# A change to a kernel

A Trainium2 kernel in raw Bass. Each change is traced through the code before it is run; then its result is given, and at the end why.

## The inputs

From the reference program:

~~~python
kernel_name = 'mk_decoder_preln_d1_seqx_r4_af5c03'
~~~

The reference program's inputs, by name, type and shape:

~~~text
x: float32 [8, 256, 512]
ctx_2048: float32 [8, 256, 512]
L0_attn_Wq: float32 [512, 512]
L0_attn_Wkv: float32 [512, 512]
L0_attn_Wo: float32 [512, 512]
L0_attn_bo: float32 [512]
L0_xattn_ssm_kernel: float32 [32, 512]
L0_xattn_D: float32 [32]
L0_ffn_gate_w: float32 [64, 512]
L0_ffn_e_bias: float32 [64]
L0_ffn_w1: float32 [64, 256, 512]
L0_ffn_w2: float32 [64, 512, 256]
L0_ffn_shared_up_w: float32 [1024, 512]
L0_ffn_shared_down_w: float32 [512, 1024]
~~~

## The kernel

This version passes the check below. Parts that the changes do not touch are left out, as marked.

~~~python
import numpy as np
from contextlib import ExitStack
import concourse.bass as bass
from concourse import mybir
P = 128
B, S, D = 8, 256, 512
T = B * S
NT = T // P
DC = D // P
H, KVH, HD = 16, 8, 32
NEG = -1e9
WIN, GLOB = 128, 64
PAIRS = B // 2
QK = D + D // 2
QB = 3
SH, SD = 32, 8
NPAIR = 36
E, K, NG, TKG, CAP, I = 64, 6, 8, 4, 128, 256
SHD = 1024
ROWS = T + P
XW = D + E
EPS = 1e-5
TILES3 = list(range(1, NT, 2)) + list(range(0, NT, 2))
NBANK = 8
class Fills:
    def __init__(self, before, names, times=1):
        self.before, self.at, per = list(before), {}, [0] * NBANK
        for name, bank in names:
            assert name not in self.at, name
            self.at[name] = (bank, per[bank])
            per[bank] += 1
        self.per = per
        self.after = [a + times * b for a, b in zip(before, per)]
    def bank(self, name):
        return self.at[name][0]
    def free(self, name, i=0):
        bank, n = self.at[name]
        return (self.before[bank] + n + 1) + i * self.per[bank]
    def drained(self, name, i=0):
        return self.free(name, i) + 1
    def all_drained(self, bank):
        return self.after[bank] + 1
    def filled(self, name, i=0):
        bank, n = self.at[name]
        return (self.before[bank] + n + 1) + i * self.per[bank]
def program(nc, a, out):
    f32, u32 = mybir.dt.float32, mybir.dt.uint32
    ALU, ACT, AX = mybir.AluOpType, mybir.ActivationFunctionType, mybir.AxisListType
    V, G, A, TE = nc.vector, nc.gpsimd, nc.scalar, nc.tensor
    ds = bass.ds
    toep = nc.dram_tensor("toeplitz_rows", (SH, P + D), f32, kind="Internal").ap()
    xrows = nc.dram_tensor("token_rows", (ROWS, XW), f32, kind="Internal").ap()
    ctx = ExitStack()
    with ctx:
        def sb(name, shape, dt=f32):
            return ctx.enter_context(nc.sbuf_tensor(name, shape, dt))
        def sem(name):
            return ctx.enter_context(nc.semaphore(name))
        X = sb("residual", [P, NT, D])
        QT2 = sb("features_T", [P, DC, T])
        x3T = QT2
        ident = sb("ident", [P, P])
# ... lines 63 to 69 left out
        zeros = sb("zeros", [P, D])
# ... lines 71 to 78 left out
        AREA = 34400
        arena = sb("arena", [P, AREA])
        place = [0]
        def carve(shape, at=None, rows=P):
            n = int(np.prod(shape))
            if at is not None:
                place[0] = at
            v = arena[0:rows, place[0]:place[0] + n]
            place[0] += n
            assert place[0] <= AREA, place[0]
            if len(shape) > 1:
                names = "abcde"[:len(shape)]
                v = v.rearrange(f"p ({' '.join(names)}) -> p {' '.join(names)}",
                                **{c: s for c, s in zip(names, shape)})
            return v
# ... lines 94 to 107 left out
        pT = carve([KVH, QB, P])
# ... lines 109 to 123 left out
        NTR = 4
# ... lines 125 to 133 left out
        NW, AHEAD = 8, 6
# ... lines 135 to 140 left out
        NX = 4
        x3 = carve([NX, D], at=0)
        W = carve([NT, E], at=9216)
# ... lines 144 to 162 left out
        UE, NY = 8, 4
        GROUP = 2 * UE
        LINKS = GROUP + 1
# ... lines 166 to 176 left out
        ps = ctx.enter_context(nc.psum_tensor("ps", [P, NBANK, 512], f32))
# ... lines 178 to 207 left out
        conv_used = [sem(f"head_slot{k}_products_taken") for k in range(NTR)]
# ... lines 209 to 237 left out
        def rot(*fills):
            for f in fills:
                names.append((f, turn[0] % NBANK))
                turn[0] += 1
        def scores(b, c):
            rot(*[("s", b, c, g) for g in range(4)])
        def prepared_fills(part):
            rot(*{"xT": [("xT", u) for u in range(4)],
                  "qk": [(f, m) for m in range(3) for f in "qk"],
                  "kqT": [(f, m) for m in range(3) for f in ("kT", "qT")]}[part])
        def pair_fills(more):
# ... lines 249 to 266 left out
            rot(*[("pT", 1, 0, q) for q in range(QB)])
            rot(*[("pT", 1, 1, q) for q in range(QB)])
            if more:
                prepared_fills("kqT")
# ... lines 271 to 277 left out
        names = []
        pair_fills(True)
        FA = Fills(FA0.after, names, PAIRS - 1)
        names = []
        pair_fills(False)
        FA1 = Fills(FA.after, names)
        FQ = Fills(FA1.after, [(("x2T", t), 4 + t % 4) for t in range(NT)])
        names = [(("o", t), 4 * (t % 2) + t // 2 % 4) for t in sorted(range(NT), key=lambda t: t % 2)]
        names += [(("x3T", t), 4 + k % 4) for k, t in enumerate(TILES3)]
        names += [(("logit", 0), 2), (("logit", 1), 3)]
        names += [(("selT", q), 4 + q) for q in range(2)] + [(("idxT",), 7)]
        FC = Fills(FQ.after, names)
# ... lines 290 to 293 left out
        FS = Fills(FC.after, names)
        FE = Fills(FS.after, [(("xgT", s), s % 2) for s in range(UE)] + [(("h", s), 2 + s % 2) for s in range(UE)]
# ... lines 296 to 299 left out
        def _(sp):
            sp.dma_start(X[:, 0:4, :], a["x"][0:4 * P, :].rearrange("(t p) d -> p t d", p=P)).then_inc(x_loaded, 16)
            def load(dst, name, s):
                sp.dma_start(dst, a[name]).then_inc(s, 16)
# ... lines 304 to 310 left out
            load(dcol[:], "skip", small_loaded)
            for s in (*empt, *conv_used, *conv_filled, *y_filled, *y_ready, hsq_ready, tile_ready):
                sp.sem_inc(s, 1)
            sp.sem_inc(scatter_landed, 5)
# ... lines 315 to 321 left out
            sp.wait_ge(consts_ready, 1)
            sp.dma_start(out[T:ROWS, :], zeros[:]).then_inc(zero_written, 16)
            sp.dma_start(xrows[T:ROWS, 0:D], zeros[:]).then_inc(zero_written, 16)
            sp.dma_start(xrows[T:ROWS, D:XW], zeros[:, 0:E]).then_inc(zero_written, 16)
            sp.wait_ge(pad_ready, 1)
            sp.dma_start(toep[:], kpad[:]).then_inc(toep_written, 16)
            sp.wait_ge(full[FA1.bank(("vmid",))], FA1.filled(("vmid",)))
            sp.wait_ge(toep_written, 16)
            toep_v = bass.AP(toep.tensor, 1, [[P + D, SH], [1, P], [1, D]])
            with sp.Fori(0, SH // NTR) as i:
                for s in range(NTR):
                    sp.wait_ge(conv_filled[s], i + 1)
# ... lines 334 to 343 left out
            def load_expert(s, i):
                sp.dma_start(wring[s], a["wexp"][ds((i * UE + s) * P, P), :]).then_inc(wexp_loaded[s], 16)
# ... lines 346 to 359 left out
        def _(pool):
            G.memset(ident[:], 0.0)
            G.memset(minus_half[:], -0.5)
            G.memset(zeros[:], 0.0)
            G.memset(kpad[:, 0:P], 0.0)
            G.iota(tile_rows[:], [[P, NT // 4]], base=T // 4, channel_multiplier=1, allow_small_or_imprecise_dtypes=True)
            G.drain()
            G.affine_select(out=ident[:], in_=ident[:], compare_op=ALU.not_equal, fill=1.0, base=0,
                            pattern=[[-1, P]], channel_multiplier=1).then_inc(consts_ready, 1)
            def ln1_rstd(i):
                pool.wait_ge(stats_ready, i + 1)
                G.tensor_tensor(rstd1[:], rstd1[:], minus_half[:, 0:4], ALU.pow).then_inc(rstd_ready, 1)
            def add_bias(i):
                pool.wait_ge(xln_ready, i * 4 + 4)
                G.tensor_tensor(X[:, ds(i * 4, 4), :], X[:, ds(i * 4, 4), :],
                                bo.unsqueeze(1).broadcast_to((P, 4, D)), ALU.add).then_inc(bo_added, 1)
            def rotate(F, n):
                for m in range(3):
                    for f in "kq":
                        pool.wait_ge(empt[F.bank((f, m))], F.drained((f, m), n))
                    G.tensor_tensor(roped[:, m, :], by_cos[:, m, :], by_sin[:, m, :], ALU.add).then_inc(rope_ready, 1)
            def softmax(b, c, i):
                pool.wait_ge(inverse_ready, i * 4 + (2 * b + c + 1))
                for q in range(QB):
                    e = prob[:, b, 4 * c:4 * c + 4, q, :]
                    G.tensor_tensor(e, e, rinv[:, b, 4 * c:4 * c + 4, q:q + 1].broadcast_to((P, 4, P)), ALU.mult)\
                     .then_inc(prob_ready, 1)
            def attention(F, n, i, more):
                softmax(0, 0, i)
                if more:
                    ln1_rstd(i + 1)
                softmax(0, 1, i)
                softmax(1, 0, i)
                softmax(1, 1, i)
                if more:
                    rotate(F, n)
                    add_bias(i + 1)
# ... lines 397 to 400 left out
            pool.wait_ge(consts_ready, 1)
            one_hot = [ident[:, 32 * k:32 * k + B].unsqueeze(2).broadcast_to((P, B, 64)) for k in range(4)]
            G.tensor_tensor(pick, one_hot[0], one_hot[1], ALU.add)
            for k in (2, 3):
# ... lines 405 to 408 left out
            with pool.Fori(0, PAIRS - 1) as i:
                attention(FA, i, i, True)
            attention(FA1, 0, PAIRS - 1, False)
            def pair_products(s, i):
# ... lines 413 to 417 left out
                M = DC * B
# ... lines 419 to 428 left out
            def half_sums(s, i):
                pool.wait_ge(conv_used[s], i + 2)
                pv = prodb[:, s % 2, 2 * B:, :, :].rearrange("p m j k -> p (m j) k")
                G.tensor_tensor(halfsum[:, s % 2].rearrange("p m j k -> p (m j) k"), pv[:, :, 0:4], pv[:, :, 4:8],
                                ALU.add).then_inc(half_ready, 1)
# ... lines 434 to 436 left out
            G.tensor_tensor(rstd[:], rstd[:], minus_half[:], ALU.pow).then_inc(rstd2_ready, 1)
            last = SH // NTR - 1
            with pool.Fori(0, last) as i:
                for s in range(NTR):
# ... lines 441 to 446 left out
            for t in range(0, NT, 2):
                pool.wait_ge(empt[FC.bank(("o", t))], FC.drained(("o", t)))
                G.tensor_tensor(X[:, t, :], X[:, t, :], oeven[:, t // 2, :], ALU.add).then_inc(even_added, 1)
            for half in range(2):
# ... lines 451 to 453 left out
            pool.wait_ge(sel_ready, 1)
            G.iota(rev, [[-1, T // 2]], base=T // 2, channel_multiplier=0, allow_small_or_imprecise_dtypes=True)
            G.iota(slotno, [[1, P]], base=0, channel_multiplier=0, allow_small_or_imprecise_dtypes=True)\
             .then_inc(rev_ready, 1)
            for c in range(2):
# ... lines 459 to 467 left out
            def gather(s):
                pool.indirect_dma_start(xg[:, s, :], None, xrows, bass.IndirectOffsetOnAxis(ap=idxg[:, s:s + 1], axis=0))\
                    .then_inc(xg_loaded[s], 16)
            def scatter(s, i, before):
                pool.wait_ge(y_ready[s % NY], i * (UE // NY) + (s // NY + 2))
                if before is not None:
                    pool.wait_ge(added, before)
                    pool.sem_inc(scatter_landed, 1)
                pool.indirect_dma_start(out, bass.IndirectOffsetOnAxis(ap=idxs[:, s % NY:s % NY + 1], axis=0),
                                        ysb[:, s % NY, :], None, compute_op=ALU.add).then_inc(added, 16)
                if before is not None:
                    pool.wait_ge(scatter_begun, i * UE + s)
                G.tensor_tensor(begun_mark[:], minus_half[:, 0:1], minus_half[:, 0:1], ALU.mult).then_inc(scatter_begun, 1)
            def scatter_tiles(j):
                pool.wait_ge(tile_ready, j + 2)
                pool.wait_ge(added, j * (16 * LINKS) + 16 * (GROUP - 1))
                pool.sem_inc(scatter_landed, 1)
                pool.indirect_dma_start(out.rearrange("(r g) d -> r (g d)", g=2),
                                        bass.IndirectOffsetOnAxis(ap=idxt[:, 0:1], axis=0),
                                        ytile.rearrange("p g d -> p (g d)"), None, compute_op=ALU.add)\
                    .then_inc(added, 16)
# ... lines 489 to 494 left out
            def group(j, more):
                for r in range(GROUP):
                    n = r + 1
                    if n == GROUP - 1:
                        scatter_tiles(j)
                    if n < GROUP:
                        scatter(n % UE, j * 2 + n // UE, j * (16 * LINKS) + 16 * (n if n < GROUP - 1 else n + 1))
                    elif more:
                        scatter(0, j * 2 + 2, j * (16 * LINKS) + 16 * LINKS)
                    if more or r < UE:
                        gather(r % UE)
            with pool.Fori(0, last) as j:
                group(j, True)
            group(last, False)
        @block.scalar
        def _(act):
            def load(dst, name, s):
                act.dma_start(dst, a[name]).then_inc(s, 16)
            def evacuate(fills, name, i, dst, src, scale=None):
                bank = fills.bank(name)
                act.wait_ge(full[bank], fills.filled(name, i))
                kw = {} if scale is None else {"scale": scale}
                A.activation(dst, src, ACT.Copy, **kw).then_inc(empt[bank], 1)
            def quad(bank, rows=P):
                return ps[0:rows, bank, :].rearrange("p (c t) -> p c t", c=4)
            def exps(b, c, i):
                for k in range(4 * c, 4 * c + 4):
                    act.wait_ge(max_ready, i * 16 + (8 * b + k + 1))
                    for q in range(QB):
                        ins = A.activation(prob[:, b, k, q, :], prob[:, b, k, q, :], ACT.Exp,
                                           bias=negmax[:, b, k, q:q + 1], scale=1.0,
                                           accum_out=rowsum[:, b, k, q:q + 1])
                    ins.then_inc(exp_ready, 1)
            def probs_T(F, n, b, c):
                for q in (0, 2):
                    name = ("pT", b, c, q)
                    evacuate(F, name, n, pT[:, 4 * c:4 * c + 4, q, :], quad(F.bank(name)))
            def by_token(o):
                return o.rearrange("p r (q t) -> p r q t", t=64)
            def by_block(bank):
                return ps[:, bank, 0:QB * P].rearrange("p (q r t) -> p r q t", q=QB, r=2)
            def attended(F, n, b):
                name = ("pv", b, 0)
                evacuate(F, name, n, by_token(oT[:, 0:2, b * QB * 64:(b + 1) * QB * 64]), by_block(F.bank(name)))
            def gate_exps(i):
                act.wait_ge(asum_ready, i + 1)
                A.activation(edec, asum, ACT.Exp, scale=-1.0).then_inc(edec_ready, 1)
            def tokens_T(F, n):
                for u in range(4):
                    name = ("xT", u)
                    src = quad(F.bank(name))
                    if u == 2:
                        act.wait_ge(full[F.bank(name)], F.filled(name, n))
                        A.activation(xlnT[:, :, 1, 64:P], src[:, :, 0:64], ACT.Copy)
                        A.activation(xlnT[:, :, 1, 0:64], src[:, :, 64:P], ACT.Copy).then_inc(empt[F.bank(name)], 1)
                    else:
                        evacuate(F, name, n, xlnT[:, :, {0: 0, 1: 2, 3: 3}[u], :], src)
            def middle_v(F, n):
                bank = F.bank(("vmid",))
                act.wait_ge(full[bank], F.filled(("vmid",), n))
                for b in range(2):
                    for q in (1, 2):
                        ins = A.activation(vkey[0:64, b, q, :], ps[64 * b:64 * b + 64, bank, 0:D // 2], ACT.Copy)
                ins.then_inc(empt[bank], 1)
            def qk_T(F, n):
                bank = F.bank(("kT", 0))
                act.wait_ge(full[bank], F.filled(("kT", 0), n))
                A.activation(kT[:, :, :, 0:64], ps[:, bank, 0:2 * P].rearrange("p (c b t) -> p b c t", c=2, b=2),
                             ACT.Copy).then_inc(empt[bank], 1)
                for m in range(3):
                    evacuate(F, ("qT", m), n, qT[:, m, :, :, :].rearrange("p n k t -> p k n t"),
                             quad(F.bank(("qT", m))).rearrange("p k (n t) -> p k n t", n=2))
# ... lines 567 to 589 left out
            with act.Fori(0, PAIRS - 1) as i:
                attention(FA, i, i, True)
            attention(FA1, 0, PAIRS - 1, False)
            for t in range(NT):
                name = ("x2T", t)
                evacuate(FQ, name, 0, QT2[:, :, t * P:(t + 1) * P], quad(FQ.bank(name)))
            load(suT, "suT", ffnw_loaded)
            load(sdT, "sdT", ffnw_loaded)
# ... lines 598 to 601 left out
            qv = QT2[:].rearrange("p l (b s) -> p (l b) s", b=B)
            with act.Fori(0, SH // NTR) as i:
                for s in range(NTR):
                    h = i * NTR + s
                    act.wait_ge(conv_used[s], i + 1)
                    A.activation(qx[:, s, :, :], qv[:, :, ds(h * SD, SD)], ACT.Copy).then_inc(qx_ready, 1)
            for t in range(0, NT, 2):
                evacuate(FC, ("o", t), 0, oeven[:, t // 2, :], ps[:, FC.bank(("o", t)), :])
            for t in TILES3:
                name = ("x3T", t)
                evacuate(FC, name, 0, x3T[:, :, t * P:(t + 1) * P], quad(FC.bank(name)))
            for k in range(2):
                act.wait_ge(full[2 + k], FC.filled(("logit", k)))
                A.activation(t1[:, 8 * k:8 * k + 8, :], ps[:, 2 + k, :].rearrange("p (t e) -> p t e", e=E),
                             ACT.Exp, scale=-1.0).then_inc(empt[2 + k], 1)
# ... lines 617 to 643 left out
        def _(dve):
            def heads(v):
                return v.rearrange("p (h d) -> p h d", d=HD)
            def scores_out(F, n, b, c):
                for g in range(4 + 1):
# ... lines 649 to 656 left out
                    if g:
                        dve.wait_ge(empt[F.bank(("s", b, c, g - 1))], F.drained(("s", b, c, g - 1), n))
                        V.tensor_reduce(negmax[:, b, 4 * c + g - 1, :], prob[:, b, 4 * c + g - 1, :, :],
                                        axis=AX.X, op=ALU.max, negate=True).then_inc(max_ready, 1)
            def probs_T(F, n, b, c):
                name = ("pT", b, c, 1)
                bank = F.bank(name)
                dve.wait_ge(full[bank], F.filled(name, n))
                V.tensor_copy(pT[:, 4 * c:4 * c + 4, 1, :], ps[:, bank, :].rearrange("p (g t) -> p g t", g=4))\
                 .then_inc(empt[bank], 1)
            def inverse_sums(b, c, i):
                dve.wait_ge(exp_ready, i * 16 + (2 * b + c + 1) * 4)
                V.reciprocal(rinv[:, b, 4 * c:4 * c + 4, :], rowsum[:, b, 4 * c:4 * c + 4, :]).then_inc(inverse_ready, 1)
            def attended(F, n, b):
                name = ("pv", b, 1)
                bank = F.bank(name)
                dve.wait_ge(full[bank], F.filled(name, n))
                V.tensor_copy(oT[:, 2:4, b * QB * 64:(b + 1) * QB * 64].rearrange("p r (q t) -> p r q t", t=64),
                              ps[:, bank, 0:QB * P].rearrange("p (q r t) -> p r q t", q=QB, r=2))\
                 .then_inc(empt[bank], 1)
            def token_sums(F, n, i):
                for u in range(4):
                    dve.wait_ge(empt[F.bank(("xT", u))], F.drained(("xT", u), n))
                V.tensor_reduce(xsum[:, ds(i, 1), :, :].rearrange("p i c u -> p (i c u)"),
                                xlnT.rearrange("p c u t -> p (c u) t"), axis=AX.X, op=ALU.add)
            def add_token_sums():
                V.drain()
                V.tensor_tensor(msum, xsum[:, :, :, 0:2], xsum[:, :, :, 2:4], ALU.add).then_inc(msum_ready, 1)
            def value_means(F, n):
                bank = F.bank(("vmean",))
                dve.wait_ge(full[bank], F.filled(("vmean",), n))
                V.tensor_scalar(vmean, ps[:, bank, 0:2 * B].rearrange("p (c b) -> p c b", c=2).unsqueeze(2)
                                .broadcast_to((P, 2, 4, B)), 1.0 / S, None, ALU.mult).then_inc(empt[bank], 1)
            def first_rows(F, n, j):
                bank = F.bank(("first", j))
                dve.wait_ge(bo_added, j + 1)
                dve.wait_ge(full[bank], F.filled(("first", j), n))
                for b in range(2):
                    xt = X[0:64, 4 * j + 2 * b, :]
                    ins = V.tensor_tensor(xt, xt, ps[64 * b:64 * b + 64, bank, :], ALU.add)
                ins.then_inc(empt[bank], 1)
            def first_stats(F, n, j):
                bank = F.bank(("first", j))
                dve.wait_ge(empt[bank], F.drained(("first", j), n))
                for b in range(2):
                    V.bn_stats(stats[:, 4 * j + 2 * b, :], X[:, 4 * j + 2 * b, :])
# ... lines 703 to 715 left out
            def ln2_stats(F, n, part, i):
                bank = F.bank(("wo", part))
                dve.wait_ge(empt[bank], F.drained(("wo", part), n))
                V.bn_stats(stats[:, ds(i * 4 + (2 * part + 1), 1), :].rearrange("p t d -> p (t d)"),
                           X[:, ds(i * 4 + (2 * part + 1), 1), :].rearrange("p t d -> p (t d)"))
            def ln1_stats(i):
                dve.wait_ge(x_loaded, i * 16 + 32)
                for u in range(4):
                    V.bn_stats(stats1[:, u, :], X[:, ds(i * 4 + u, 1), :].rearrange("p t d -> p (t d)"))
                V.drain()
                for u in range(4):
                    V.bn_aggr(meanvar1[:, u, :], stats1[:, u, :])
                V.drain()
                V.tensor_scalar(rstd1[:], meanvar1[:, :, 1], EPS, None, ALU.add).then_inc(stats_ready, 1)
            def ln1(i):
                dve.wait_ge(rstd_ready, i + 1)
                for u in range(4):
                    V.tensor_scalar(xln[:, u, :], X[:, ds(i * 4 + u, 1), :].rearrange("p t d -> p (t d)"),
                                    meanvar1[:, u, 0:1], rstd1[:, u:u + 1], ALU.subtract, ALU.mult)\
                     .then_inc(xln_ready, 1)
            def gate_sums():
                V.drain()
                V.tensor_reduce(asum, xln, axis=AX.X, op=ALU.add, apply_absolute_value=True).then_inc(asum_ready, 1)
            def query_gate(i):
                dve.wait_ge(edec_ready, i + 1)
                V.tensor_scalar(edec, edec, 1.0, None, ALU.add)
                V.drain()
                V.reciprocal(cgate[0:64, 0:1], edec[64:P, 0:1])
                V.reciprocal(cgate[64:P, 0:1], edec[64:P, 2:3])
                V.reciprocal(cgate[:, 1:2], edec[:, 1:2])
                V.reciprocal(cgate[:, 2:3], edec[:, 3:4])
                V.drain()
            def upper_v(F, n):
                bank = F.bank(("vhi",))
                dve.wait_ge(full[bank], F.filled(("vhi",), n))
                v = ps[:, bank, :].rearrange("p (b d) -> p b d", b=2)
                V.tensor_copy(vkey[:, :, 0, :], v)
                V.tensor_copy(vkey[64:P, :, 1, :], v[64:P])
                V.tensor_copy(vkey[64:P, :, 2, :], v[0:64]).then_inc(empt[bank], 1)
# ... lines 755 to 775 left out
            def upper_keys(F, n):
                for b in range(2):
                    name = ("kT", 1 + b)
                    bank = F.bank(name)
                    dve.wait_ge(full[bank], F.filled(name, n))
                    V.tensor_copy(kT[:, b, :, 64:192], ps[:, bank, 0:2 * P].rearrange("p (c t) -> p c t", c=2))\
                     .then_inc(empt[bank], 1)
# ... lines 783 to 842 left out
            with dve.Fori(0, PAIRS - 1) as i:
                attention(FA, i, i, True)
            attention(FA1, 0, PAIRS - 1, False)
            V.drain()
# ... lines 847 to 851 left out
            for t in range(NT):
                if t >= 4:
                    dve.wait_ge(full[FQ.bank(("x2T", t - 4))], FQ.filled(("x2T", t - 4)))
                V.tensor_scalar(xl2[:, t % 4, :], X[:, t, :], meanvar[:, t, 0:1], rstd[:, t:t + 1],
                                ALU.subtract, ALU.mult).then_inc(xl2_ready, 1)
            def head_products(s, i):
# ... lines 858 to 863 left out
                M = DC * B
                def view(flat, at, *dims):
                    return bass.AP(flat.tensor, flat.offset + at, [list(flat.ap[0])] + [list(d) for d in dims])
# ... lines 867 to 874 left out
                V.tensor_tensor(view(pr, 18, (32, 2 * M), (8, 2), (1, 2)), view(y, 3, (32, 2 * M), (1, 2), (16, 2)),
                                view(q, 0, (4, 2 * M), (0, 2), (1, 2)), ALU.mult).then_inc(conv_used[s], 1)
            def head_sums(s, i):
                dve.wait_ge(conv_used[s], i + 2)
                o = O2.rearrange("p l b s -> p (l b) s")[:, :, ds((i * NTR + s) * SD, SD)]
                V.tensor_reduce(o[:, 0:2 * B, :], prodb[:, s % 2, 0:2 * B], axis=AX.X, op=ALU.add)
                dve.wait_ge(half_ready, i * NTR + s + 1)
                V.tensor_reduce(o[:, 2 * B:, :], halfsum[:, s % 2], axis=AX.X, op=ALU.add).then_inc(conv_done, 1)
            head_products(0, 0)
            last = SH // NTR - 1
            with dve.Fori(0, last) as i:
                for s in range(NTR):
# ... lines 887 to 893 left out
            def ln3_stats(t):
                if t % 2:
                    dve.wait_ge(empt[FC.bank(("o", t))], FC.drained(("o", t)))
                else:
                    dve.wait_ge(even_added, t // 2 + 1)
                V.bn_stats(stats[:, t, :], X[:, t, :])
            def ln3_variances(tiles):
                V.drain()
                for t in tiles:
                    V.bn_aggr(meanvar[:, t, :], stats[:, t, :])
                V.drain()
                g = tiles[0]
                V.tensor_scalar(rstd[:].rearrange("p (k g) -> p g k", g=2)[:, g, :],
                                meanvar[:].rearrange("p (k g) s -> p g k s", g=2)[:, g, :, 1], EPS, None,
                                ALU.add).then_inc(stats3_ready, 1)
            odd, even = TILES3[:NT // 2], TILES3[NT // 2:]
            for t in odd:
                bank = FC.bank(("o", t))
                dve.wait_ge(full[bank], FC.filled(("o", t)))
                V.tensor_tensor(X[:, t, :], X[:, t, :], ps[:, bank, :], ALU.add).then_inc(empt[bank], 1)
                if t > 1:
# ... lines 915 to 919 left out
            for k, t in enumerate(TILES3):
# ... lines 921 to 926 left out
                if k >= NX:
                    before = ("x3T", TILES3[k - NX])
                    dve.wait_ge(full[FC.bank(before)], FC.filled(before))
                    dve.wait_ge(x3_written[k % NX], 16 * (k // NX))
                V.tensor_scalar(x3[:, k % NX, :], X[:, t, :], meanvar[:, t, 0:1], rstd[:, t:t + 1],
                                ALU.subtract, ALU.mult).then_inc(x3_ready[k % NX], 1)
            dve.wait_ge(ffnw_loaded, 16 * 5)
            for k in range(2):
                dve.wait_ge(empt[2 + k], FC.drained(("logit", k)))
            tile64 = (P, NT, E)
            V.tensor_scalar(t1, t1, 1.0, None, ALU.add)
# ... lines 938 to 1031 left out
            for q in range(2):
                bank = FC.bank(("selT", q))
                dve.wait_ge(full[bank], FC.filled(("selT", q)))
                V.tensor_tensor(key[:, q * 512:(q + 1) * 512], ps[:, bank, :], rev[:, q * 512:(q + 1) * 512],
                                ALU.mult).then_inc(empt[bank], 1)
            V.drain()
            def best_keys(dst, src, rounds=range(CAP // 8)):
                for r in rounds:
                    V.max(dst[:, 8 * r:8 * r + 8], src)
                    V.drain()
                    if r < CAP // 8 - 1:
                        V.match_replace(src, dst[:, 8 * r:8 * r + 8], src, 0.0)
                        V.drain()
            def shared_out(c, j):
                bank = FS.bank(("dn", c, j))
                dve.wait_ge(full[bank], FS.filled(("dn", c, j)))
                V.tensor_tensor(X[:, 4 * c + j, :], X[:, 4 * c + j, :], ps[:, bank, :], ALU.add)\
                 .then_inc(empt[bank], 1)
# ... lines 1050 to 1065 left out
            shared_out(1, 0)
            bank = FC.bank(("idxT",))
            dve.wait_ge(full[bank], FC.filled(("idxT",)))
            V.tensor_copy(idxU[:, 0:E], ps[:, bank, 0:E]).then_inc(empt[bank], 1)
            V.memset(idxU[:, E:E + UE], 0)
# ... lines 1071 to 1074 left out
            def hidden_squared(s, i):
                bank = FE.bank(("h", s))
                dve.wait_ge(empt[bank], FE.drained(("h", s), i))
                V.tensor_tensor(hsq[:, s % 2, :, :], hrel[:, s % 2, :, :], hrel[:, s % 2, :, :], ALU.mult)\
                 .then_inc(hsq_ready, 1)
# ... lines 1080 to 1087 left out
                    if s == UE - 1:
                        dve.wait_ge(full[7], FE.filled(("tile_dn",), i))
                        if g == 0:
                            dve.wait_ge(scatter_landed, j * LINKS + NY)
                        V.tensor_copy(ytile[:, g, :], ps[:, 7, :]).then_inc(empt[7], 1)
                        if g == 1:
                            V.tensor_copy(idxt[:], tile_rows[:, ds(j, 1)])
                            V.drain().then_inc(tile_ready, 1)
                    dve.wait_ge(y_filled[s], i + 2)
                    dve.wait_ge(scatter_landed, j * LINKS + (r + 1 if r < NY - 1 else r + 2))
                    dve.wait_ge(xg_loaded[s], i * 16 + 16)
                    V.tensor_copy(idxs[:, s % NY:s % NY + 1], idxU[:, ds(i * UE + s, 1)])
                    V.tensor_copy(idxg[:, s:s + 1], idxU[:, ds(i * UE + (s + UE), 1)])
                    V.tensor_scalar(ysb[:, s % NY, :], ps[:, 4 + s % 2, :], xg[:, s, ds(i * UE + (D + s), 1)], None, ALU.mult)\
                     .then_inc(y_ready[s % NY], 1)
                    if s in (1, 3):
                        k = s // 2
                        dve.wait_ge(empt[6], FE.drained(("tile_up", k), i))
                        units = htile[:, 4 * k:4 * k + 4, :]
                        V.tensor_tensor(units, units, units, ALU.mult).then_inc(htile_ready, 1)
            hidden_squared(0, 0)
            with dve.Fori(0, E // GROUP - 1) as j:
                experts(j, 0, True)
                experts(j, 1, True)
            experts(E // GROUP - 1, 0, True)
            experts(E // GROUP - 1, 1, False)
        @block.tensor
        def _(pe):
            def fill(fills, name, i=0):
                bank = fills.bank(name)
                pe.wait_ge(empt[bank], fills.free(name, i))
                return bank
            def wait_drained(F, n, names, then):
                latest = {}
                for name in names:
                    bank, turn = F.at[name]
                    if bank not in latest or turn > F.at[latest[bank]][1]:
                        latest[bank] = name
                for bank, name in latest.items():
                    if bank != F.bank(then):
                        pe.wait_ge(empt[bank], F.drained(name, n))
            def product(out_ap, pairs):
                for n, (lhsT, rhs) in enumerate(pairs):
                    ins = TE.matmul(out_ap, lhsT, rhs, start=(n == 0), stop=(n == len(pairs) - 1))
                return ins
            def probs_T(F, n, b, c, i):
                for q in range(QB):
                    pe.wait_ge(prob_ready, i * 12 + ((2 * b + c) * QB + q + 1))
                    bank = fill(F, ("pT", b, c, q), n)
                    for g in range(4):
                        ins = TE.transpose(ps[:, bank, g * P:(g + 1) * P], prob[:, b, 4 * c + g, q, :], ident[:])
                    ins.then_inc(full[bank], 1)
            def scores(F, n, b, c):
                for q in range(QB):
                    m, half = (0, b) if q == 0 else (1 + b, q - 1)
                    for g in range(4):
                        rows = slice(32 * g, 32 * g + 32)
                        bank = F.bank(("s", b, c, g))
                        if q == 0:
                            fill(F, ("s", b, c, g), n)
                        keys = (kT[rows, b, c, 64:192],
                                kT[rows, b, c, :].rearrange("p (n t) -> p n t", t=64)[:, 0:3:2, :],
                                kT[rows, b, c, 0:P])[q]
                        ins = TE.matmul(ps[:, bank, q * P:(q + 1) * P], qT[rows, m, half, 2 * c:2 * c + 2, :], keys,
                                        start=True, stop=True)
                        if q == QB - 1:
                            ins.then_inc(full[bank], 1)
            def attend(F, n, b):
                for c in range(2):
                    wait_drained(F, n, [("pT", b, c, q) for q in range(QB)], ("pv", b, c))
                    bank = fill(F, ("pv", b, c), n)
                    for q in range(QB):
                        at = q if b else (2, 0, 1)[q]
                        for g in range(4):
                            ins = TE.matmul(ps[32 * g:32 * g + 32, bank, at * P:(at + 1) * P],
                                            vkey[:, b, q, c * P + 32 * g:c * P + 32 * g + 32], pT[:, 4 * c + g, q, :],
                                            start=True, stop=True)
                    ins.then_inc(full[bank], 1)
            def value_means(F, n):
                pe.wait_ge(msum_ready, 1)
                bank = fill(F, ("vmean",), n)
                for c in range(2):
                    ins = product(ps[:, bank, c * B:(c + 1) * B].rearrange("p (i b) -> p i b", b=2),
                                  [(wkv[:, k, D // 2 + c * P:D // 2 + (c + 1) * P], msum[:, :, k, :]) for k in range(DC)])
                ins.then_inc(full[bank], 1)
            def mean_out_parts(F, n):
                wait_drained(F, n, [("vmean",)], ("mean_out",))
                bank = fill(F, ("mean_out",), n)
                for k in range(4):
                    ins = TE.matmul(ps[32 * k:32 * k + 32, bank, :], vmean[:, k // 2, :, :].rearrange("p r b -> p (r b)"),
                                    wo[:, k, :], start=True, stop=True)
                ins.then_inc(full[bank], 1)
            def first_rows(F, n, j):
                wait_drained(F, n, [("mean_out",)], ("first", j))
                bank = fill(F, ("first", j), n)
                TE.matmul(ps[:, bank, :], pick[:, 2 * j:2 * j + 2, :].rearrange("p b t -> p (b t)"), mean_out,
                          start=True, stop=True).then_inc(full[bank], 1)
            def project(F, n, part):
                wait_drained(F, n, [("pv", b, c) for b in range(2) for c in range(2) if b == part or part == "mid"],
                             ("wo", part))
                bank = fill(F, ("wo", part), n)
                at = {0: 0, "mid": P, 1: 2 * P}[part]
                product(ps[:, bank, :], [(oT[:, k, at:at + P], wo[:, k, :]) for k in range(4)]).then_inc(full[bank], 1)
# ... lines 1191 to 1193 left out
            def tokens_in(F, n, i):
                for u in range(4):
                    pe.wait_ge(xln_ready, i * 4 + u + 1)
                    bank = fill(F, ("xT", u), n)
                    for c in range(DC):
                        ins = TE.transpose(ps[:, bank, c * P:(c + 1) * P], xln[:, u, c * P:(c + 1) * P], ident[:])
                    ins.then_inc(full[bank], 1)
            def qk(F, n):
                wait_drained(F, n, [("xT", u) for u in range(4)], ("q", 0))
                for m in range(3):
                    for f, w, width in (("q", wq, D), ("k", wkv, D // 2)):
                        bank = fill(F, (f, m), n)
                        product(ps[:, bank, 0:width], [(tokens[m](c), w[:, c, 0:width]) for c in range(DC)])\
                            .then_inc(full[bank], 1)
            def values(F, n):
                for name, rows in (("vhi", tokens[1:]), ("vmid", tokens[:1])):
                    bank = fill(F, (name,), n)
                    for b in range(len(rows)):
                        ins = product(ps[:, bank, b * 256:(b + 1) * 256],
                                      [(rows[b](c), wkv[:, c, D // 2:D]) for c in range(DC)])
                    ins.then_inc(full[bank], 1)
            def qk_T(F, n, i):
                for m in range(3):
                    pe.wait_ge(rope_ready, i * 3 + m + 1)
                    bank = fill(F, ("kT", m), n)
                    for c in range(2):
                        ins = TE.transpose(ps[:, bank, c * P:(c + 1) * P], roped[:, m, D + c * P:D + (c + 1) * P], ident[:])
                    ins.then_inc(full[bank], 1)
                    bank = fill(F, ("qT", m), n)
                    for k in range(4):
                        ins = TE.transpose(ps[:, bank, k * P:(k + 1) * P], roped[:, m, k * P:(k + 1) * P], ident[:])
                    ins.then_inc(full[bank], 1)
            def qk_T_out(F, n):
                for m in range(3):
                    for f in ("kT", "qT"):
                        pe.wait_ge(empt[F.bank((f, m))], F.drained((f, m), n))
# ... lines 1230 to 1240 left out
                    mean_out_parts(F, n)
                probs_T(F, n, 0, 1, i)
                scores(F, n, 1, 1)
                if more:
                    qk(F, n)
                else:
                    first_rows(F, n, 0)
                    first_rows(F, n, 1)
                attend(F, n, 0)
                probs_T(F, n, 1, 0, i)
                probs_T(F, n, 1, 1, i)
                if more:
                    qk_T(F, n, i + 1)
                else:
                    first_rows(F, n, 2)
                    first_rows(F, n, 3)
                attend(F, n, 1)
                project(F, n, 0)
                project(F, n, "mid")
                project(F, n, 1)
                if more:
                    qk_T_out(F, n)
            tokens_in(FA0, 0, 0)
            pe.wait_ge(w_loaded, 16 * 2)
            qk(FA0, 0)
            qk_T(FA0, 0, 0)
            qk_T_out(FA0, 0)
            pe.wait_ge(tables_loaded, 16 * 4)
            with pe.Fori(0, PAIRS - 1) as i:
                attention(FA, i, i, True)
            attention(FA1, 0, PAIRS - 1, False)
            def convolve(s, i):
                pe.wait_ge(head_loaded[s], i * 32 + 32)
                pe.wait_ge(kv_ready, i * NTR + s + 1)
                pe.wait_ge(conv_used[(s + 2) % NTR], i + (s // 2 + 1))
                for lt in range(DC):
                    ins = product(ps[:, 4 * (s % 2) + lt, :].rearrange("p (u n) -> p u n", n=16)[:, :, 0:9],
                                  [(tring[:, s, (lt - mt) * P:(lt - mt + 1) * P],
                                    kvb[:, s, mt * B:(mt + 1) * B, :].rearrange("p b n -> p (b n)"))
                                   for mt in range(lt + 1)])
                ins.then_inc(conv_filled[s], 1)
            for k in range(4):
                pe.wait_ge(empt[k], FQ.all_drained(k))
            convolve(0, 0)
            for t in range(NT):
                pe.wait_ge(xl2_ready, t + 1)
                bank = fill(FQ, ("x2T", t))
                for c in range(DC):
                    ins = TE.transpose(ps[:, bank, c * P:(c + 1) * P], xl2[:, t % 4, c * P:(c + 1) * P], ident[:])
                ins.then_inc(full[bank], 1)
            for k in range(4, NBANK):
                pe.wait_ge(empt[k], FQ.all_drained(k))
            with pe.Fori(0, SH // NTR - 1) as i:
                for s in range(NTR):
                    convolve((s + 1) % NTR, i + (s + 1) // NTR)
            for s in range(1, NTR):
                convolve(s, SH // NTR - 1)
            pe.wait_ge(conv_done, SH // 2 + 2)
            pe.wait_ge(conv_used[NTR - 2], SH // NTR + 1)
            for k, t in enumerate(sorted(range(NT), key=lambda t: t % 2)):
                if k == NT // 2:
                    pe.wait_ge(conv_done, SH + 2)
                bank = fill(FC, ("o", t))
                at = (t % 2) * P
                for c in range(DC):
                    ins = TE.transpose(ps[:, bank, c * P:(c + 1) * P], O2[:, c, t // 2, at:at + P], ident[:])
                ins.then_inc(full[bank], 1)
            def logits(t):
                name = ("x3T", t)
                pe.wait_ge(empt[FC.bank(name)], FC.drained(name))
                bank = fill(FC, ("logit", t // 8))
                ins = product(ps[:, bank, (t % 8) * E:(t % 8 + 1) * E],
                              [(x3T[:, c, t * P:(t + 1) * P], gwT[:, c, :]) for c in range(DC)])
                if t in (NT // 2 - 2, NT - 2):
                    ins.then_inc(full[bank], 1)
            pe.wait_ge(ffnw_loaded, 16 * 5)
            for k, t in enumerate(TILES3):
                pe.wait_ge(x3_ready[k % NX], k // NX + 1)
                bank = fill(FC, ("x3T", t))
                for c in range(DC):
                    ins = TE.transpose(ps[:, bank, c * P:(c + 1) * P], x3[:, k % NX, c * P:(c + 1) * P], ident[:])
                ins.then_inc(full[bank], 1)
                if k:
                    logits(TILES3[k - 1])
            logits(TILES3[-1])
            def shared_up(c, js):
                for j in js:
                    bank = fill(FS, ("up", c, j))
                    product(ps[:, bank, :], [(suT[:, k, j * P:(j + 1) * P], x3T[:, k, c * 512:(c + 1) * 512])
                                             for k in range(DC)]).then_inc(full[bank], 1)
            def shared_down(c, js):
                pe.wait_ge(hid_ready, (c + 1) * (SHD // P))
                for j in js:
                    bank = fill(FS, ("dn", c, j))
                    product(ps[:, bank, :], [(hid[:, c % 2, k, j * P:(j + 1) * P], sdT[:, k, :])
                                             for k in range(SHD // P)]).then_inc(full[bank], 1)
            shared_up(0, range(SHD // P))
            shared_up(1, range(3))
            pe.wait_ge(sel_ready, 1)
            for q in range(2):
                bank = fill(FC, ("selT", q))
                for k in range(4):
                    ins = TE.transpose(ps[:, bank, k * P:(k + 1) * P],
                                       sel[:, 4 * q + k, :, :].rearrange("p h e -> p (h e)"), ident[:])
                ins.then_inc(full[bank], 1)
            shared_up(1, range(3, SHD // P))
            shared_down(0, range(4))
            shared_down(1, range(3))
            pe.wait_ge(idxf_ready, 1)
            bank = fill(FC, ("idxT",))
            TE.transpose(ps[:, bank, 0:E], idxf, ident[0:E, 0:E]).then_inc(full[bank], 1)
            shared_down(1, range(3, 4))
            def tokens_T(s, i):
                pe.wait_ge(xg_loaded[s], i * 16 + 16)
                bank = fill(FE, ("xgT", s), i)
                for c in range(DC):
                    ins = TE.transpose(ps[:, bank, c * P:(c + 1) * P], xg[:, s, c * P:(c + 1) * P], ident[:])
                ins.then_inc(full[bank], 1)
            def hidden(s, i):
                pe.wait_ge(empt[FE.bank(("xgT", s))], FE.drained(("xgT", s), i))
                pe.wait_ge(wexp_loaded[s], i * 16 + 16)
                bank = fill(FE, ("h", s), i)
                for j in range(2):
                    ins = product(ps[:, bank, j * P:(j + 1) * P],
                                  [(wring[s][:, c * I + j * P:c * I + (j + 1) * P], xgT[:, s % 2, c, :])
                                   for c in range(DC)])
                ins.then_inc(full[bank], 1)
            def outputs(s, i):
                pe.wait_ge(hsq_ready, i * UE + (s + 2))
                pe.wait_ge(y_ready[(s - 2) % NY], i * (UE // NY) + ((s - 2) // NY + 2))
                product(ps[:, 4 + s % 2, :], [(hsq[:, s % 2, j, :], wring[s][:, DC * I + j * D:DC * I + (j + 1) * D])
                                              for j in range(2)]).then_inc(y_filled[s], 1)
            def tile_part(s, j, g):
                i = j * 2 + g
                rows = [x3T[:, c, T // 2:T].rearrange("p (j t g) -> p j t g", t=P, g=2)[:, ds(j, 1), :, g]
                        .rearrange("p j t -> p (j t)") for c in range(DC)]
                if s in (0, 2):
                    k = s // 2
                    bank = fill(FE, ("tile_up", k), i)
                    for u in range(4):
                        ins = product(ps[:, bank, u * P:(u + 1) * P],
                                      [(suT[:, c, (4 * k + u) * P:(4 * k + u + 1) * P], rows[c]) for c in range(DC)])
                    ins.then_inc(full[bank], 1)
                if s in (5, 6):
                    if s == 5:
                        pe.wait_ge(htile_ready, i * 2 + 2)
                        fill(FE, ("tile_dn",), i)
                    for k in range(4 * (s - 5), 4 * (s - 5) + 4):
                        ins = TE.matmul(ps[:, 7, :], htile[:, k, :], sdT[:, k, :], start=(k == 0), stop=(k == 7))
                    if s == 6:
                        ins.then_inc(full[7], 1)
# ... lines 1392 to 1396 left out
            def experts(j, g, more):
                i = j * 2 + g
                for s in range(UE):
                    if more or s < UE - 2:
                        tokens_T((s + 2) % UE, i + (s + 2) // UE)
                    if more or s < UE - 1:
                        hidden((s + 1) % UE, i + (s + 1) // UE)
                    outputs(s, i)
                    tile_part(s, j, g)
            with pe.Fori(0, E // GROUP - 1) as j:
                experts(j, 0, True)
                experts(j, 1, True)
            experts(E // GROUP - 1, 0, True)
            experts(E // GROUP - 1, 1, False)
def constants():
# ... lines 1412 to 1420 left out
    slopes = np.power(f(2.0) ** f(-0.5), np.arange(1, H + 1, dtype=f)).astype(f)
    bias = np.zeros((P, KVH, QB, P), f)
    keys = [np.arange(128, 256), np.concatenate([np.arange(64, 128), np.arange(192, 256)]), np.arange(64, 192)]
    row = np.arange(P)
# ... lines 1425 to 1429 left out
    tri = np.tile((np.arange(8)[None, :] < np.arange(8)[:, None]).astype(f).reshape(1, 64), (P, 1))
    return rope, bias, tri
def kernel(x, ctx_2048, L0_attn_Wq, L0_attn_Wkv, L0_attn_Wo, L0_attn_bo, L0_xattn_ssm_kernel, L0_xattn_D,
# ... lines 1433 to 1435 left out
    C = np.ascontiguousarray
# ... lines 1437 to 1439 left out
    wo = np.asarray(L0_attn_Wo).reshape(2, 4, 2, HD, D).transpose(0, 2, 1, 3, 4).reshape(D, D)
    ctx = np.asarray(ctx_2048).reshape(B, SH, SD, DC, P)[..., ::-1]
    ctx = np.concatenate([ctx, ctx[:, :, :4]], 2).transpose(1, 4, 3, 0, 2)
    w1 = np.asarray(L0_ffn_w1).transpose(0, 2, 1).reshape(E, DC, P, I).transpose(0, 2, 1, 3).reshape(E, P, DC * I)
    w2 = np.asarray(L0_ffn_w2).transpose(0, 2, 1).reshape(E, 2, P, D).transpose(0, 2, 1, 3).reshape(E, P, 2 * D)
    arrays = {
# ... lines 1446 to 1448 left out
        "rope": C(rope), "bias": C(bias), "tri": C(tri),
        "kern": C(np.asarray(L0_xattn_ssm_kernel)), "skip": C(np.asarray(L0_xattn_D).reshape(SH, 1)),
        "ctxE": C(ctx.reshape(SH * P, DC * B * 12)),
        "suT": chunked(np.asarray(L0_ffn_shared_up_w).T), "sdT": chunked(np.asarray(L0_ffn_shared_down_w).T),
        "gwT": chunked(np.asarray(L0_ffn_gate_w).T),
# ... lines 1454 to 1457 left out
    aps = {n: nc.dram_tensor(n, v.shape, mybir.dt.from_np(v.dtype), kind="ExternalInput").ap()
           for n, v in arrays.items()}
    out = nc.dram_tensor("out", (ROWS, D), mybir.dt.float32, kind="ExternalOutput").ap()
# ... lines 1461 to 1464 left out
~~~

## The check

Each version is built for the chip and then run in the instruction-level simulator with its race detector on. The run must end, and the outputs must be finite and agree with the reference within bounds. A version can fail by a data race, a semaphore race, a deadlock, NaN or inf, wrong values, a read of memory that it has not written, or a refusal by the build. The simulator fills memory that was never written with NaN and refuses most reads of bytes that still belong to an earlier tile.

## Change 1, to the kernel above

~~~diff
--- before.py
+++ after.py
@@ -1130,10 +1130,15 @@
                 for n, (lhsT, rhs) in enumerate(pairs):
                     ins = TE.matmul(out_ap, lhsT, rhs, start=(n == 0), stop=(n == len(pairs) - 1))
                 return ins
+            def keep_clock(bank, count):
+                for k in range(count):
+                    TE.matmul(ps[:, bank, :], ident[:], zeros[:], start=True, stop=True)
             def probs_T(F, n, b, c, i):
                 for q in range(QB):
+                    bank = fill(F, ("pT", b, c, q), n)
+                    if q == 0 and b == c == 0:
+                        keep_clock(bank, 2)
                     pe.wait_ge(prob_ready, i * 12 + ((2 * b + c) * QB + q + 1))
-                    bank = fill(F, ("pT", b, c, q), n)
                     for g in range(4):
                         ins = TE.transpose(ps[:, bank, g * P:(g + 1) * P], prob[:, b, 4 * c + g, q, :], ident[:])
                     ins.then_inc(full[bank], 1)
@@ -1283,8 +1288,10 @@
                 pe.wait_ge(empt[k], FQ.all_drained(k))
             convolve(0, 0)
             for t in range(NT):
+                bank = fill(FQ, ("x2T", t))
+                if t == 0:
+                    keep_clock(bank, 4)
                 pe.wait_ge(xl2_ready, t + 1)
-                bank = fill(FQ, ("x2T", t))
                 for c in range(DC):
                     ins = TE.transpose(ps[:, bank, c * P:(c + 1) * P], xl2[:, t % 4, c * P:(c + 1) * P], ident[:])
                 ins.then_inc(full[bank], 1)
@@ -1298,9 +1305,11 @@
             pe.wait_ge(conv_done, SH // 2 + 2)
             pe.wait_ge(conv_used[NTR - 2], SH // NTR + 1)
             for k, t in enumerate(sorted(range(NT), key=lambda t: t % 2)):
+                bank = fill(FC, ("o", t))
                 if k == NT // 2:
+                    pe.wait_ge(conv_used[NTR - 1], SH // NTR + 1)
+                    keep_clock(bank, 2)
                     pe.wait_ge(conv_done, SH + 2)
-                bank = fill(FC, ("o", t))
                 at = (t % 2) * P
                 for c in range(DC):
                     ins = TE.transpose(ps[:, bank, c * P:(c + 1) * P], O2[:, c, t // 2, at:at + P], ident[:])
@@ -1315,8 +1324,10 @@
                     ins.then_inc(full[bank], 1)
             pe.wait_ge(ffnw_loaded, 16 * 5)
             for k, t in enumerate(TILES3):
+                bank = fill(FC, ("x3T", t))
+                if k == 0:
+                    keep_clock(bank, 8)
                 pe.wait_ge(x3_ready[k % NX], k // NX + 1)
-                bank = fill(FC, ("x3T", t))
                 for c in range(DC):
                     ins = TE.transpose(ps[:, bank, c * P:(c + 1) * P], x3[:, k % NX, c * P:(c + 1) * P], ident[:])
                 ins.then_inc(full[bank], 1)
~~~

### Trace

1. Hunks.
   - `keep_clock(bank, count)` is new: `count` matmuls `ident.T @ zeros` into all 512 columns of one bank, start and stop set, no semaphore.
   - `probs_T`: `fill` moves above the `prob_ready` wait; 2 warm-up matmuls go into the bank of ("pT",0,0,0).
   - x2T loop: `fill` moves above `xl2_ready`; 4 matmuls at t=0.
   - "o" loop: `fill` moves to the top; at k=8 there is a new `conv_used[3]` wait for 9, then 2 matmuls, then the `conv_done` wait.
   - x3T loop: `fill` moves above `x3_ready`; 8 matmuls at k=0.

2. Operands. `ident` is [128,128] and `zeros` [128,512], both fp32 SBUF; the output is 512 fp32, 2048 bytes, exactly one bank. K=128, M=128, N=512 fits the limit of 512 columns into one bank. This is legal on TensorE.

3. Is `zeros` written before PE reads it? Pool runs `G.memset(zeros[:], 0.0)`, then `G.drain()`, then the `affine_select` that increments `consts_ready`. PE's first warm-up comes after `tokens_in`, which waits `xln_ready`; DVE's `ln1` increments that after `rstd_ready`, incremented by Pool's `ln1_rstd`. The first Pool call lies in omitted lines, but `ident`, made after the drain, is already read by those same transposes. The printed later uses of `zeros` are DMA sources, so reads only.

4. Accumulation state. A first matmul clears the written-bits of its whole bank, as the Trainium skill's PSUM page states, and each warm-up writes all 512 columns, so an open group or live data there would be harmed. Each warm-up therefore needs an idle bank; the next steps check that. Afterwards the bank holds zeros with bits set, and transposes over 512 columns replace them. TensorE matmuls complete in program order, per the TensorE page, so the `full` increment on the last transpose also covers the warm-ups.

5. pT. `fill` waits `empt[bank]` for `before + n + 1 + i*per`. The extra 1 is SP's initial `sem_inc(s, 1)`; the rest counts every earlier fill's drain. At i=0, a middle trip and the last, the wait means all previous tenants were read out. Increments sit on the last reader, such as `evacuate`'s activation or the third copy of `upper_v`. Could the swapped waits deadlock? Both old waits preceded the first transpose with no PE instruction between; the warm-ups signal nothing, so the set of conditions is unchanged. `attention` and `pair_fills` are partly left out, but the count used is the one already guarding the transposes.

6. x2T at t=0: bank 4, n=0, wait for `FA1.after[4]+1`, meaning all attention fills of bank 4 are drained. `convolve(0,0)` just issued uses banks `4*(0%2)+lt`, 0 to 3, so its reader on another engine touches other banks. At t=4, bank 4 needs x2T 0 evacuated by ACT, which waits only on `full`. At t=15, bank 7 likewise. No cycle.

7. "o" at k=8: t=1, bank 4. Bank 4 was also used by odd convolution slots, which `empt` does not count. Does the warm-up overwrite convolution output still being read? Previously `conv_done >= SH+2` protected it; the warm-up now runs before that. Slots 1 and 3 use banks 4 to 7. The last slot 1 is covered since `convolve(3,7)` waits `conv_used[1] >= 7+2 = 9`. The last slot 3 needs `conv_used[3]` = 1 + 8 products = 9, and the new wait asks `SH // NTR + 1` = 9. That is the same handover that `convolve` relies on before refilling a bank and that `conv_used[NTR - 2]` gives for banks 0 to 3. `head_products` is partly left out; its final printed `tensor_tensor` carries the increment. `head_sums` reads `prodb` and `halfsum`, not PSUM.

8. Can 9 be reached? `convolve(3,7)` is issued before this loop, and the last DVE products need nothing from odd "o" tiles. The value is the final count, so no later increment confuses the wait. The first eight k use banks 0 to 3 without warm-ups; ACT evacuates them into `oeven`, so k=4 reuse proceeds.

9. x3T at k=0: TILES3[0]=1, bank 4. "o" tiles 1 and 9 precede it there, so n=2 and the wait is `FQ.after[4]+3`: both were read by DVE's adds into X, whose increments carry it. At k=4, the fill needs ACT's evacuation of k=0, which awaits only `full`. Logits accumulate in banks 2 and 3, untouched by the eight warm-ups; each 64-column group closes before another begins.

10. Weighing: the riskiest access is the warm-up into bank 4 before `conv_done`; `pe.wait_ge(conv_used[NTR - 1], SH // NTR + 1)` closes it. The other three sit behind a `fill` covering all tenants. No fault was found, so the forecast is a pass, with some doubt left for omitted lines.

Verdict before the run: it passes the check (chance of passing: 92 in 100).

### Result

The version passed the check. It also gave the right result on a Trainium2 chip.

## Why change 1 passed

A near version failed with a data race:

~~~text
PsumBankConflict: PSUM bank conflict (core 0): PE WRITE(ps) and the earlier DVE READ(ps) both use PSUM bank 4, partitions 0-31, and nothing orders them: the earlier instruction is DVE instruction #635 and engine PE is only synchronized with DVE instructions through #628.
Prior Instruction I-2361 : DVE TensorTensor out=[dt.float32@arena_set+19602:[[34400, 128], [32, 64], [8, 2], [1, 2]]] in=[dt.float32@ps_set+2051:[[4096, 128], [32, 64], [1, 2], [16, 2]], dt.float32@arena_set+17280:[[34400, 128], [4, 64], [0, 2], [1, 2]]] op=AluOpType.mult  update:S[head_slot3_products_taken]++1
[cut]
~~~

From that version to this one:

~~~diff
--- before.py
+++ after.py
@@ -1308,5 +1308,6 @@
                 bank = fill(FC, ("o", t))
                 if k == NT // 2:
-                    keep_clock(bank, 4)
+                    pe.wait_ge(conv_used[NTR - 1], SH // NTR + 1)
+                    keep_clock(bank, 2)
                     pe.wait_ge(conv_done, SH + 2)
                 at = (t % 2) * P
~~~

The most breakable place is the "o" loop at `k == NT // 2`, where t=1 puts the warm-up into bank 4. `fill(FC, ("o", t))` counts only fills tracked through `empt`; the convolution writes banks 4 to 7 for odd slots outside that count, and DVE reads those products out of PSUM. Before the change, `pe.wait_ge(conv_done, SH + 2)` stood ahead of the first odd transpose. The warm-up now precedes it, so `pe.wait_ge(conv_used[NTR - 1], SH // NTR + 1)` must cover the last slot 3 reader: one initial increment plus 8 products gives 9.

The near version has `keep_clock(bank, 4)` without that wait. Its message names a PE write and a DVE read of bank 4, the DVE instruction being the `TensorTensor` that updates `head_slot3_products_taken`, which is `conv_used[3]`. PE was synchronized with DVE only through #628, and the reader is #635. The added wait is on that very increment. The count of 4 or 2 matmuls does not order anything. The deciding rule, that two engines may not touch one bank and quadrant unordered, is in the message and in the PSUM page of the Trainium skill.

The trace in hindsight. The forecast was right. Step 7 decided it: it found the uncounted convolution use of bank 4 and closed it with the wait for 9, which the near version's message confirms from the other side. Recounted: 1 + 8 = 9 for slot 3, 7 + 2 = 9 for slot 1, and FQ.after[4]+3 for x3T at n=2 all hold. Steps 3, 5 and 7 leaned partly on left-out lines (the first Pool call, `attention` and `pair_fills`, `head_products`); the passing run settles those doubts, and the message shows the slot 3 reader carrying the increment.

To carry over. When PE writes are added ahead of an existing wait, list every earlier tenant of the PSUM bank, including those its fill counter does not count, and check that a wait still standing before the new write covers each one's last reader.
